# Carrying the first attention layer's softmax denominator inside the gathered feature rows: eight heads of 64 features plus a one, with the matching table, ring, matmul, evacuation and ELU layouts

A Trainium2 kernel in raw Bass, reviewed for correctness before it was run.

## The reference

~~~python
import numpy as np
import jax
import jax.numpy as jnp
def _softmax(x, axis=-1):
    return jax.nn.softmax(x, axis=axis)
def _gelu(x):
    return jax.nn.gelu(x, approximate=True)
def _silu(x):
    return jax.nn.silu(x)
def _sigmoid(x):
    return jax.nn.sigmoid(x)
def _layernorm(x, axis=-1, eps=1e-05):
    m = jnp.mean(x, axis=axis, keepdims=True)
    v = jnp.var(x, axis=axis, keepdims=True)
    return (x - m) / jnp.sqrt(v + eps)
def _scatter_add(tgt, idx, src, axis=0):
    return tgt.at[idx].add(src)
def _segment_sum(src, seg, n):
    return jax.ops.segment_sum(src, seg, n)
kernel_name = 'mk_gnn_preln_d2_gnn_r16_6123b6'
def setup_inputs(seed: int=0):
    np.random.seed(seed)
    _w = jnp.asarray
    def _rec_inputs():
        import jax
        import jax.numpy as jnp
        _gk = jax.random.key(seed)
        x = -0.0003713 + 1 * jax.random.normal(jax.random.fold_in(_gk, 1), (3125, 256), jnp.float32)
        src = jax.random.randint(jax.random.fold_in(_gk, 2), (100000,), 0, 3125, jnp.int32)
        dst = jax.random.randint(jax.random.fold_in(_gk, 3), (100000,), 0, 3125, jnp.int32)
        _o = jnp.argsort(dst, stable=True)
        src = src[_o]
        dst = dst[_o]
        edge_weight = jax.random.uniform(jax.random.fold_in(_gk, 12), (100000,), jnp.float32, 0.0, 0.999999)
        return (x, src, dst, edge_weight)
    x, src, dst, edge_weight = _rec_inputs()
    def _L0_gnn_setup():
        import jax, jax.numpy as jnp
        import numpy as np
        N_NODES = 3125
        N_EDGES = 50000
        NODE_DIM = 256
        HIDDEN_DIM = 256
        LN_EPS = 1e-05
        def _spmm(src, dst, w, x, n):
            return jax.ops.segment_sum(w[:, None] * x[src], dst, num_segments=n)
        def _layer_norm(x, g, b):
            mu = jnp.mean(x, -1, keepdims=True)
            var = jnp.mean(jnp.square(x - mu), -1, keepdims=True)
            return (x - mu) * jax.lax.rsqrt(var + LN_EPS) * g + b
        key = jax.random.key(seed)
        ks = jax.random.split(key, 8)
        d, h = (NODE_DIM, HIDDEN_DIM)
        return {'node_features': jax.random.normal(ks[0], (N_NODES, d), jnp.float32), 'src': jax.random.randint(ks[1], (N_EDGES,), 0, N_NODES, jnp.int32), 'dst': jax.random.randint(ks[2], (N_EDGES,), 0, N_NODES, jnp.int32), 'edge_weight': jax.random.uniform(ks[3], (N_EDGES,), jnp.float32), 'W1': jax.random.normal(ks[4], (d, h), jnp.float32) / np.sqrt(d), 'b1': jnp.zeros((h,), jnp.float32), 'g1': jnp.ones((h,), jnp.float32), 'be1': jnp.zeros((h,), jnp.float32), 'W2': jax.random.normal(ks[5], (h, h), jnp.float32) / np.sqrt(h), 'b2': jnp.zeros((h,), jnp.float32), 'g2': jnp.ones((h,), jnp.float32), 'be2': jnp.zeros((h,), jnp.float32), 'Wp': jax.random.normal(ks[6], (h, d), jnp.float32) / np.sqrt(h), 'bp': jnp.zeros((d,), jnp.float32)}
    _L0_gnn_all = _L0_gnn_setup()
    _L0_gnn_in = {k: v for k, v in _L0_gnn_all.items() if k in ('W1', 'b1', 'g1', 'be1', 'W2', 'b2', 'g2', 'be2', 'Wp', 'bp')}
    del _L0_gnn_all
    def _L1_gnn_setup():
        import jax, jax.numpy as jnp
        import numpy as np
        N_NODES = 625
        N_RAND_EDGES = 20000
        IN_DIM = 256
        HIDDEN = 64
        HEADS = 8
        OUT_DIM = 256
        NEG_SLOPE = 0.2
        def gat_conv(x, W, attn_l, attn_r, src, dst, n_nodes):
            H, D = attn_l.shape
            feat = (x @ W).reshape(n_nodes, H, D)
            el = jnp.einsum('nhd,hd->nh', feat, attn_l)
            er = jnp.einsum('nhd,hd->nh', feat, attn_r)
            e = jax.nn.leaky_relu(el[src] + er[dst], NEG_SLOPE)
            m = jax.ops.segment_max(e, dst, num_segments=n_nodes)
            ex = jnp.exp(e - m[dst])
            denom = jax.ops.segment_sum(ex, dst, num_segments=n_nodes)
            alpha = ex / denom[dst]
            out = jax.ops.segment_sum(alpha[:, :, None] * feat[src], dst, num_segments=n_nodes)
            return out.reshape(n_nodes, H * D)
        key = jax.random.key(seed)
        ks = jax.random.split(key, 9)
        h = jax.random.normal(ks[0], (N_NODES, IN_DIM), dtype=jnp.float32)
        src = jnp.concatenate([jax.random.randint(ks[1], (N_RAND_EDGES,), 0, N_NODES, dtype=jnp.int32), jnp.arange(N_NODES, dtype=jnp.int32)])
        dst = jnp.concatenate([jax.random.randint(ks[2], (N_RAND_EDGES,), 0, N_NODES, dtype=jnp.int32), jnp.arange(N_NODES, dtype=jnp.int32)])
        def glorot(k, shape):
            fan = shape[0] + shape[-1]
            s = jnp.sqrt(2.0 / fan).astype(jnp.float32)
            return jax.random.normal(k, shape, dtype=jnp.float32) * s
        W1 = glorot(ks[3], (IN_DIM, HEADS * HIDDEN))
        attn_l1 = glorot(ks[4], (HEADS, HIDDEN))
        attn_r1 = glorot(ks[5], (HEADS, HIDDEN))
        W2 = glorot(ks[6], (HEADS * HIDDEN, OUT_DIM))
        attn_l2 = glorot(ks[7], (1, OUT_DIM))
        attn_r2 = glorot(ks[8], (1, OUT_DIM))
        return {'h': h, 'W1': W1, 'attn_l1': attn_l1, 'attn_r1': attn_r1, 'W2': W2, 'attn_l2': attn_l2, 'attn_r2': attn_r2, 'src': src, 'dst': dst}
    _L1_gnn_all = _L1_gnn_setup()
    _L1_gnn_in = {k: v for k, v in _L1_gnn_all.items() if k in ('W1', 'attn_l1', 'attn_r1', 'W2', 'attn_l2', 'attn_r2')}
    del _L1_gnn_all
    return {'x': x, 'src': src, 'dst': dst, 'edge_weight': edge_weight, 'L0_gnn_W1': _L0_gnn_in['W1'], 'L0_gnn_b1': _L0_gnn_in['b1'], 'L0_gnn_g1': _L0_gnn_in['g1'], 'L0_gnn_be1': _L0_gnn_in['be1'], 'L0_gnn_W2': _L0_gnn_in['W2'], 'L0_gnn_b2': _L0_gnn_in['b2'], 'L0_gnn_g2': _L0_gnn_in['g2'], 'L0_gnn_be2': _L0_gnn_in['be2'], 'L0_gnn_Wp': _L0_gnn_in['Wp'], 'L0_gnn_bp': _L0_gnn_in['bp'], 'L1_gnn_W1': _L1_gnn_in['W1'], 'L1_gnn_attn_l1': _L1_gnn_in['attn_l1'], 'L1_gnn_attn_r1': _L1_gnn_in['attn_r1'], 'L1_gnn_W2': _L1_gnn_in['W2'], 'L1_gnn_attn_l2': _L1_gnn_in['attn_l2'], 'L1_gnn_attn_r2': _L1_gnn_in['attn_r2']}
def reference(x, src, dst, edge_weight, L0_gnn_W1, L0_gnn_b1, L0_gnn_g1, L0_gnn_be1, L0_gnn_W2, L0_gnn_b2, L0_gnn_g2, L0_gnn_be2, L0_gnn_Wp, L0_gnn_bp, L1_gnn_W1, L1_gnn_attn_l1, L1_gnn_attn_r1, L1_gnn_W2, L1_gnn_attn_l2, L1_gnn_attn_r2):
    import jax
    import jax.numpy as jnp
    def _L0_gnn_ref(node_features, src, dst, edge_weight, W1, b1, g1, be1, W2, b2, g2, be2, Wp, bp):
        import jax, jax.numpy as jnp
        import numpy as np
        N_NODES = 3125
        N_EDGES = 50000
        NODE_DIM = 256
        HIDDEN_DIM = 256
        LN_EPS = 1e-05
        def _spmm(src, dst, w, x, n):
            return jax.ops.segment_sum(w[:, None] * x[src], dst, num_segments=n)
        def _layer_norm(x, g, b):
            mu = jnp.mean(x, -1, keepdims=True)
            var = jnp.mean(jnp.square(x - mu), -1, keepdims=True)
            return (x - mu) * jax.lax.rsqrt(var + LN_EPS) * g + b
        n = node_features.shape[0]
        x = node_features
        for W, b, g, be in ((W1, b1, g1, be1), (W2, b2, g2, be2)):
            agg = _spmm(src, dst, edge_weight, x, n)
            h = (x + agg) @ W + b
            x = jax.nn.gelu(_layer_norm(h, g, be), approximate=False)
        return x @ Wp + bp
    def _L1_gnn_ref(h, W1, attn_l1, attn_r1, W2, attn_l2, attn_r2, src, dst):
        import jax, jax.numpy as jnp
        import numpy as np
        N_NODES = 625
        N_RAND_EDGES = 20000
        IN_DIM = 256
        HIDDEN = 64
        HEADS = 8
        OUT_DIM = 256
        NEG_SLOPE = 0.2
        def gat_conv(x, W, attn_l, attn_r, src, dst, n_nodes):
            H, D = attn_l.shape
            feat = (x @ W).reshape(n_nodes, H, D)
            el = jnp.einsum('nhd,hd->nh', feat, attn_l)
            er = jnp.einsum('nhd,hd->nh', feat, attn_r)
            e = jax.nn.leaky_relu(el[src] + er[dst], NEG_SLOPE)
            m = jax.ops.segment_max(e, dst, num_segments=n_nodes)
            ex = jnp.exp(e - m[dst])
            denom = jax.ops.segment_sum(ex, dst, num_segments=n_nodes)
            alpha = ex / denom[dst]
            out = jax.ops.segment_sum(alpha[:, :, None] * feat[src], dst, num_segments=n_nodes)
            return out.reshape(n_nodes, H * D)
        n = h.shape[0]
        x = gat_conv(h, W1, attn_l1, attn_r1, src, dst, n)
        x = jax.nn.elu(x)
        out = gat_conv(x, W2, attn_l2, attn_r2, src, dst, n)
        return out
    h = jnp.maximum(_layernorm(x, axis=-1), 0.0)
    x = x + _L0_gnn_ref(h, src, dst, edge_weight, L0_gnn_W1, L0_gnn_b1, L0_gnn_g1, L0_gnn_be1, L0_gnn_W2, L0_gnn_b2, L0_gnn_g2, L0_gnn_be2, L0_gnn_Wp, L0_gnn_bp)
    h = jnp.maximum(_layernorm(x, axis=-1), 0.0)
    x = x + _L1_gnn_ref(h, L1_gnn_W1, L1_gnn_attn_l1, L1_gnn_attn_r1, L1_gnn_W2, L1_gnn_attn_l2, L1_gnn_attn_r2, src, dst)
    return x
_drawn_inputs = setup_inputs
def setup_inputs(seed=0):
    import zlib
    import numpy as np
    out = dict(_drawn_inputs(seed))
    spreads = {'L0_gnn_b1': (0.0, 0.8),
     'L0_gnn_g1': (1.0, 0.2),
     'L0_gnn_be1': (0.0, 0.1),
     'L0_gnn_b2': (0.0, 0.8),
     'L0_gnn_g2': (1.0, 0.2),
     'L0_gnn_be2': (0.0, 0.1),
     'L0_gnn_bp': (0.0, 0.1)}
    factors = {'L1_gnn_attn_l1': 3.543,
     'L1_gnn_attn_r1': 8.0,
     'L1_gnn_attn_l2': 8.0,
     'L1_gnn_attn_r2': 8.0}
    for name, (base, spread) in spreads.items():
        noise = np.random.default_rng([zlib.crc32(name.encode()), seed]).standard_normal(out[name].shape)
        drawn = base * np.exp(spread * noise) if base else spread * noise
        out[name] = jnp.asarray(drawn.astype(out[name].dtype))
    for name, factor in factors.items():
        out[name] = (out[name] * factor).astype(out[name].dtype)
    return out
~~~

## The kernel before

This version passed the check below.

Parts that the change does not touch are left out, as marked.

~~~python
from contextlib import ExitStack
import concourse.bass as bass
from concourse import mybir
F32 = mybir.dt.float32
I32 = mybir.dt.int32
BF16 = mybir.dt.bfloat16
F8 = mybir.dt.float8e4
ALU = mybir.AluOpType
ACT = mybir.ActivationFunctionType
AX = mybir.AxisListType.X
P = 128
N = 3125
NB = 25
NP = NB * P
LAST = N - (NB - 1) * P
E = 100000
CH = 256
NC = 391
EP = NC * CH
J = EP // P
EFULL = (P - 1) * J
NS = E // CH + NB
N1 = EP // P
NS1 = E // P + NB
SLOT = 264
NG = (J + 15) // 16
GW = 20 * P
D = 256
BIG = 1.0e30
EPS = 1e-5
class Eng:
    def __init__(self, sem):
        self.sem, self.n, self.q, self.seen = sem, 0, [], {}
    def need(self, *toks):
        for t in toks:
            if t is None:
                continue
            sem, v = t
            if self.seen.get(id(sem), 0) < v:
                self.seen[id(sem)] = v
                self.q.append(lambda e, sem=sem, v=v: e.wait_ge(sem, v))
# ... lines 42 to 59 left out
        return self.sem, self.n
def program(nc, x, src, dst, ew, w1, b1, g1, be1, w2, b2, g2, be2, wp, bp,
            gw1, al1, ar1, gw2, al2, ar2, out):
    ctx = ExitStack()
    with ctx:
        def sb(name, shape, dt=F32):
            return ctx.enter_context(nc.sbuf_tensor(name, shape, dt))
        def psum(name, shape):
            return ctx.enter_context(nc.psum_tensor(name, shape, F32))
        def sem(name):
            return ctx.enter_context(nc.semaphore(name))
        def dram(name, shape, dt=F32):
            return nc.dram_tensor(name, shape, dt).ap()
        V, T, A, G, S = (Eng(sem(f"s_{n}")) for n in "vtags")
        lands = {}
        def land(name):
            if name not in lands:
                lands[name] = Landing(sem(f"l_{name}"))
            return lands[name]
        t0 = dram("t0", [NP, D])
        t1 = dram("t1", [NP, D])
        t2 = dram("t2", [NP, 2 * D])
        t3 = dram("t3", [NP, D])
        el_d = dram("el_d", [NP, 8])
        el2_d = dram("el2_d", [NP, 1])
        h_d = dram("h_d", [EP, 8])
        h2_d = dram("h2_d", [EP, 1])
        ex_d = dram("ex_d", [NC, P, 16])
        ex2_d = dram("ex2_d", [N1, P])
        tab_d = dram("tab_d", [N1, 3 * P], I32)
        edp_d = dram("edp_d", [EP + 2], I32)
        trlo_d = dram("trlo_d", [16 * NG, P], BF16)
        trhi_d = dram("trhi_d", [16 * NG, P], BF16)
        ot_d = dram("ot_d", [P, NG * GW], F8)
        a0 = sb("a0", [P, 13000])
        a1 = sb("a1", [P, NB, D])
        xres = sb("xres", [P, NB, D])
        a3 = sb("a3", [P, 6400])
        src_n = sb("src_n", [P, J], I32)
        dst_n = sb("dst_n", [P, J], I32)
        last = sb("last", [1, 3 * P], I32)
        negh = sb("negh", [P, J])
        negt = sb("negt", [P, J])
# ... lines 103 to 129 left out
        ends = sb("ends", [1, 2], I32)
        oh = sb("oh", [P, 4, 2, P])
        oht = sb("oht", [P, 2, P])
        exb = sb("exb", [P, 8, 16])
        yt = sb("yt", [P, 2, 512])
        stat = sb("stat", [P, NB, 6])
# ... lines 136 to 140 left out
        elr = sb("elr", [P, NB, 16])
        den = sb("den", [P, NB, 8])
        sidx = sb("sidx", [P, NB], I32)
        deg = sb("deg", [P, NB])
# ... lines 145 to 151 left out
        mp = [ps[:, 512 * i:512 * (i + 1)] for i in (6, 7)]
        def bc(ap, shape):
            return ap.to_broadcast(shape)
        c_i = G.do(lambda e: e.iota(iota[:, :], [[1, P]], base=0, channel_multiplier=0, allow_small_or_imprecise_dtypes=True))
# ... lines 156 to 183 left out
        d_x = land("x").go(S, lambda e: e.dma_start(xres[:, 0:half, :], x[0:half * P, :].rearrange("(b p) n -> p b n", p=P)))
        full = E // P
        for i, d in enumerate((src, dst, ew)):
            o = tab_d if i < 2 else tab_d.bitcast(F32)
            land("tab").go(S, lambda e, i=i, d=d, o=o: e.dma_start(o[0:full, P * i:P * (i + 1)], d[0:full * P].rearrange("(c k) -> c k", k=P)))
            lo_ = last[:, P * i:P * i + E - full * P]
            lo_ = lo_ if i < 2 else lo_.bitcast(F32)
            d_last = land("last").go(S, lambda e, d=d, lo_=lo_: e.dma_start(lo_, d[full * P:E].rearrange("(o n) -> o n", o=1)), m3)
        d_tab = land("tab").go(S, lambda e: e.dma_start(tab_d[full:N1, :], last[:, :]), d_last)
        d_src = nat(src_n, src, "src", m2)
        land("x").go(S, lambda e: e.dma_start(xres[:, half:NB - 1, :], x[half * P:(NB - 1) * P, :].rearrange("(b p) n -> p b n", p=P)))
# ... lines 195 to 225 left out
        GRP = 5
        def store(t, name, b, tok):
            if b % GRP == GRP - 1:
                return land(name).go(S, lambda e: e.dma_start(
# ... lines 230 to 233 left out
        SPLIT = 13
# ... lines 235 to 247 left out
        def plan(sh, n, top, o, ci, dep):
# ... lines 249 to 251 left out
            cmp = small[:, 128:128 + 24 * n].rearrange("p (k b) -> p k b", k=n)
            v = V.do(lambda e: e.tensor_tensor(cmp, bc(sio[:, 0:n].rearrange("p (k o) -> p k o", o=1), [P, n, 24]),
                                               bc(small[:, 65:65 + 24].rearrange("p (o b) -> p o b", o=1), [P, n, 24]),
                                               ALU.is_ge), v, c_s)
            bs, cs, nbs = (small[:, o + 8 * i:o + 8 * i + n] for i in range(3))
            v = V.do(lambda e: e.tensor_reduce(bs, cmp, AX, ALU.add), v)
            V.do(lambda e: e.tensor_scalar(nbs, bs, -128.0, None, ALU.mult), v)
            v = V.do(lambda e: e.tensor_tensor(cs, sio[:, 0:n], bs, ALU.subtract), v)
            v = V.do(lambda e: e.tensor_scalar(cs, cs, float(top - 1), None, ALU.min), v)
            return V.do(lambda e: e.tensor_copy(smalli[:, ci:ci + n], cs), v)
        v_ci = plan(7, 7, N1, 304, 60, v_cnt)
# ... lines 263 to 301 left out
        NR = 6
        ring_free = [None] * 8
        oh_free = [None] * 4
        ps_free = [None] * 3
        ex_free = [None] * 8
        regs = {}
# ... lines 308 to 325 left out
        def aggregate(table, W, acc, start, side=None, ahead=None, weights=None):
            def gather(s):
                return land(f"g{s % NR1}").go(G, lambda e: e.indirect_dma_start(
                    out=a3[:, SLOT * (s % NR1):SLOT * (s % NR1) + D], out_offset=None, in_=table,
                    in_offset=bass.IndirectOffsetOnAxis(ap=src1[:, s:s + 1], axis=0)), ring1[s % NR1], ahead or start, v_tab)
            early = [gather(s) for s in range(11)] if weights else []
# ... lines 332 to 334 left out
            for s in range(NS1):
                r, so = s % NR1, s % 8
                buf = a3[:, SLOT * r:SLOT * r + W]
                g_in = early[s] if s < len(early) else gather(s)
                o = oh[:, so // 2, so % 2, :]
                ok = V.do(lambda e, s=s, o=o: e.tensor_scalar(o, iota[:, :], dl1[:, s:s + 1], wsl[:, s:s + 1], ALU.is_equal, ALU.mult),
                          ready, c_i, oh1_free[so])
                if len(pend) == 4:
                    done = pend.pop(0)()
                pp = ps[:, 512 * (s % 6):512 * (s % 6) + W]
                t = T.do(lambda e, pp=pp, o=o, buf=buf: e.matmul(pp, o, buf, start=True, stop=True), ok, g_in, ps1_free[s % 6])
                ring1[r] = oh1_free[so] = t
                def evac(s=s, t=t, pp=pp):
                    def add(e):
                        b = block_of(e, s, br1)
                        d = acc[:, bass.ds(b * W, W)]
                        return e.tensor_tensor(d, d, pp, ALU.add)
                    tok = V.do(add, t, done, v_reg)
                    ps1_free[s % 6] = tok
                    return tok
                pend.append(evac)
                if side is not None and s % 2 == 0:
                    side(s // 2)
            for f in pend:
                done = f()
            return done
        def aggregate_heads(table, acc, start, ahead, before_last):
            F, W = 512, 520
            pend = []
            done = start
            for s in range(NS):
                r = s % NR
                buf = [a3[:, (2 * r + k) * 512:(2 * r + k) * 512 + F] for k in range(2)]
                q = s % 8
                x_in = land(f"ex{q}").go(S, lambda e, s=s, q=q: e.dma_start(
                        exb[:, q, :], ex_d[bass.ds(chunk_of(e, s), 1), :, :].rearrange("o p f -> (o p) f")), ex_free[q], start, v_slots2)
                for k in range(2):
                    g_in = land(f"g{r}").go(G, lambda e, s=s, k=k, buf=buf: e.indirect_dma_start(
                        out=buf[k], out_offset=None, in_=table,
                        in_offset=bass.IndirectOffsetOnAxis(ap=srci[:, k, s:s + 1], axis=0)), ring_free[r], ahead or start, v_slots2)
                if s == NR - 1:
                    before_last()
                so = s % 4
                oks = []
                for k in range(2):
                    o = oh[:, so, k, :]
                    a = A.do(lambda e, s=s, k=k: e.activation(oht[:, k, :], iota[:, :], ACT.Abs, bias=ndl[:, k, s:s + 1]),
                             v_slots2, c_i, oh_free[so])
                    ok = A.do(lambda e, k=k, o=o: e.activation(o, oht[:, k, :], ACT.Relu, bias=1.0, scale=-1.0), a)
                    oks.append(ok)
                for k in range(2):
                    bv = buf[k].rearrange("p (h d) -> p h d", h=8)
                    mk = V.do(lambda e, k=k, bv=bv, s=s: e.tensor_tensor(
                        bv, bv, bc(exb[:, s % 8, 8 * k:8 * k + 8].rearrange("p (h o) -> p h o", o=1), [P, 8, 64]), ALU.mult), g_in, x_in)
                    oks.append(mk)
                if len(pend) == 2:
                    done = pend.pop(0)()
                pp = pbig[s % 3]
                t = None
                for k in range(2):
                    t = T.do(lambda e, pp=pp, so=so, k=k, buf=buf: e.matmul(pp[:, 0:F], oh[:, so, k, :], buf[k], start=(k == 0), stop=(k == 1)),
                             *oks, g_in, ps_free[s % 3])
                for k in range(2):
                    rhs, off = exb[:, s % 8, 8 * k:8 * k + 8], 512
                    t = T.do(lambda e, pp=pp, so=so, k=k, rhs=rhs, off=off: e.matmul(
                        pp[:, 512:512 + W - off], oh[:, so, k, :], rhs, start=(k == 0), stop=(k == 1)), x_in)
                ring_free[r] = t
                oh_free[so] = t
                ex_free[s % 8] = t
                def evac(s=s, t=t, pp=pp):
                    def add(e):
                        b = block_of(e, s, br)
                        d = acc[:, bass.ds(b * W, W)]
                        return e.tensor_tensor(d, d, pp[:, 0:W], ALU.add)
                    tok = V.do(add, t, done, v_slots2)
                    ps_free[s % 3] = tok
                    return tok
                pend.append(evac)
            for f in pend:
                done = f()
            return done
        dn = [0]
        tfree, yfree = [None, None], {}
        pfree = [None] * 8
        def bank(i):
            return ps[:, 512 * i:512 * (i + 1)]
        def turn(inp, K, y, slot, dep, shift=0.0):
            i = dn[0] % 2
            dn[0] += 1
            for k in range(K):
                t = T.do(lambda e, k=k: e.transpose(tp[i][:, P * k:P * (k + 1)], inp[:, P * k:P * (k + 1)], ident[:, :]),
                         dep, c_id, tfree[i])
            c = A.do(lambda e: e.activation(y, tp[i][:, 0:P * K], ACT.Copy, bias=shift), t, yfree.get(slot))
            tfree[i] = c
            return c
        def multiply(y, slot, K, ws, Nc, dep, pb, extra=0, bias=None):
            for k in range(K):
                t = T.do(lambda e, k=k: e.matmul(bank(pb)[:, 0:Nc], y[:, P * k:P * (k + 1)], ws[:, k, 0:Nc],
                                                 start=(k == 0), stop=(k == K - 1 and bias is None)), dep, d_wt, pfree[pb])
            if bias is not None:
                t = T.do(lambda e: e.matmul(bank(pb)[:, 0:Nc], ones[0:1, :], bias, start=False, stop=True))
            if extra:
                for k in range(K):
                    t = T.do(lambda e, k=k: e.matmul(bank(1)[:, 0:extra], y[:, P * k:P * (k + 1)], ws[:, k, Nc:Nc + extra],
                                                     start=(k == 0), stop=(k == K - 1)), pfree[1])
            yfree[slot] = t
            return t
        def ysl(slot, K=2):
            return yt[:, :, :].rearrange("p u n -> p (u n)")[:, P * K * slot:P * K * (slot + 1)]
        a1f = a1[:, :, :].rearrange("p b n -> p (b n)")
# ... lines 445 to 456 left out
        def histogram(s):
# ... lines 458 to 462 left out
            g = s // 8
            j0, jn = 16 * g, min(16, J - 16 * g)
            u = g % 2
            v1 = V.do(lambda e: e.tensor_tensor(ohl[:, u, 0:jn, :], bc(iotab[:, :].rearrange("p (o d) -> p o d", o=1), [P, jn, P]),
                                                bc(lo[:, j0:j0 + jn].rearrange("p (j o) -> p j o", o=1), [P, jn, P]), ALU.is_equal),
                      c_ib, hst["v"], hst["free"][u])
            v2 = V.do(lambda e: e.tensor_tensor(ohh[:, u, 0:jn, 0:NB], bc(iotab[:, 0:NB].rearrange("p (o d) -> p o d", o=1), [P, jn, NB]),
                                                bc(hi[:, j0:j0 + jn].rearrange("p (j o) -> p j o", o=1), [P, jn, NB]), ALU.is_equal))
            for i in range(jn):
                t = T.do(lambda e, i=i: e.matmul(mp[0][:, 0:NB], ohl[:, u, i, :], ohh[:, u, i, 0:NB],
# ... lines 473 to 482 left out
        M = {}
# ... lines 484 to 495 left out
        def k_index():
            v = V.do(lambda e: e.tensor_scalar(small[:, 480:483], ioc[:, 1:4], 25.0, None, ALU.mult), c_ic)
            v = V.do(lambda e: e.tensor_tensor(small[:, 484:487], bc(pidx[:, :], [P, 3]), small[:, 480:483], ALU.is_ge), v, c_pi)
            v = V.do(lambda e: e.tensor_reduce(small[:, 488:489], small[:, 484:487], AX, ALU.add), v)
            M["k"] = V.do(lambda e: e.scalar_tensor_tensor(out=kidx[:, :], in0=small[:, 488:489], scalar=-25.0, in1=pidx[:, :],
                                                           op0=ALU.mult, op1=ALU.add), v)
        job(k_index)
        def fold(g, at, k, i, n, c, H):
            def f():
                v = V.do(lambda e: e.tensor_tensor(ftmp[:, 0:n], g[:, k, 0:n], at[:, i, :], ALU.mult), d_wt, d_att, M.get("f"))
                M["f"] = V.do(lambda e: e.tensor_reduce(g[:, k, c:c + H], ftmp[:, 0:n].rearrange("p (h d) -> p h d", h=H), AX, ALU.add), v)
            return f
# ... lines 508 to 578 left out
        def slots2(i, tab):
            def f():
# ... lines 581 to 586 left out
                for j in range(2):
                    for k in range(4):
                        t = T.do(lambda e, k=k, j=j: e.transpose(mp[1][:, P * k:P * (k + 1)], rf2[:, k, j:CH:2], ident[:, :]), v, M["t"])
                    if i:
                        M["t"] = V.do(lambda e, j=j: e.tensor_scalar(tab[:, j, :], mp[1][:, :], -1.0, None, ALU.mult), t)
                    else:
                        M["t"] = V.do(lambda e, j=j: e.tensor_copy(tab[:, j, :], mp[1][:, :]), t)
# ... lines 594 to 609 left out
        d_t0 = land("t0").sem, land("t0").n
        tok = aggregate(t0, D, a1f, d_t0, beside)
        v_slots2 = M["t"]
        v_xb, d_hz, v_pas, d_tr = hst["x"], M["hz"], M["pas"], M["tr"]
# ... lines 614 to 617 left out
        def where_edges_begin():
            T.do(lambda e: e.matmul(mp[0][:, 0:NB], ones[:, :], deg[:, :], start=True, stop=True), v_dg, pfree[6])
            t = T.do(lambda e: e.matmul(mp[1][:, 0:NB], upper[:, :], deg[:, :], start=True, stop=True), c_up, pfree[7])
            v = V.do(lambda e: e.tensor_copy(small[:, 0:NB], mp[0][:, 0:NB]), t)
            v = V.do(lambda e: e.tensor_tensor_scan(small[:, 32:32 + NB], ones[:, 0:NB], small[:, 0:NB], 0.0, ALU.mult, ALU.add), v)
            v = V.do(lambda e: e.tensor_tensor(small[:, 64:64 + NB], small[:, 32:32 + NB], small[:, 0:NB], ALU.subtract), v)
            v = V.do(lambda e: e.tensor_tensor(small[:, 64:64 + NB], small[:, 64:64 + NB], mp[1][:, 0:NB], ALU.add), v)
            v = V.do(lambda e: e.tensor_scalar(small[:, 96:96 + NB], deg[:, :], 0.0, 1.0e6, ALU.is_equal, ALU.mult), v)
            v = V.do(lambda e: e.tensor_tensor(small[:, 64:64 + NB], small[:, 64:64 + NB], small[:, 96:96 + NB], ALU.add), v)
            v = V.do(lambda e: e.tensor_copy(sidx[:, :], small[:, 64:64 + NB]), v)
            pfree[6] = pfree[7] = v
            return v
        def conv_stages(tok, ws, ib, last, R, lags, banks=(6, 7)):
            def turned(b):
                R["y", b] = turn(a1[:, b, :], 2, ysl(b % 2), b % 2, tok)
            held = len(banks) > 2
            def product(b):
                R["p", b] = multiply(ysl(b % 2), b % 2, 2, ws, D, R["y", b], banks[b % len(banks)], bias=vec[0:1, ib, :] if held else None)
            def bias(b):
                pb = banks[b % len(banks)]
                if held:
                    R["s", b] = scale(b, stats(b, bank(pb)[:, 0:D], R["p", b]))
                    return
                v = V.do(lambda e: e.tensor_tensor(hb[:, b, :], bank(pb)[:, 0:D], vec[:, ib, :], ALU.add), R["p", b])
                pfree[pb] = v
                R["s", b] = scale(b, stats(b, hb[:, b, :], v))
            def gelu(b):
                pb = banks[b % len(banks)]
                h = bank(pb)[:, 0:D] if held else hb[:, b, :]
                v = V.do(lambda e: e.scalar_tensor_tensor(out=hb[:, b, :], in0=h, scalar=nmu[:, b:b + 1], in1=vec[:, ib + 1, :],
                                                          op0=ALU.add, op1=ALU.mult), R["s", b])
                if held:
                    pfree[pb] = v
                v = V.do(lambda e: e.scalar_tensor_tensor(out=hb[:, b, :], in0=hb[:, b, :], scalar=rstd[:, b:b + 1], in1=vec[:, ib + 2, :],
                                                          op0=ALU.mult, op1=ALU.add), v)
                R["g", b] = A.do(lambda e: e.activation(a1[:, b, :], hb[:, b, :], ACT.Gelu), v)
                if last is not None:
                    store(last, "t1", b, R["g", b])
            return tuple(zip(lags, (turned, product, bias, gelu)))
        RB = {}
        pipeline(*conv_stages(tok, w1s, 0, t1, RB, (0, 2, 3, 5), (6, 7, 0, 1)))
        d_t1 = land("t1").sem, land("t1").n
        obb = a0[:, 6400:8960].bitcast(BF16).rearrange("p (u n) -> p u n", u=2)
# ... lines 661 to 666 left out
            if s % 8 != 4 or s // 8 >= NG:
                return
            g = s // 8
            u = g % 2
            l = land(f"ob{u}").go(S, lambda e: e.dma_start(obb[:, u, 0:16 * P], trlo_d[16 * g:16 * g + 16, :].rearrange("j e -> (j e)").rearrange(
                "(o n) -> o n", o=1).to_broadcast([P, 16 * P])), d_tr, otf["b"][u], v_ob)
            for t in range(4):
                l = land(f"ob{u}").go(S, lambda e, t=t: e.dma_start(
                    obb[25 * t:25 * t + 25, u, 16 * P:GW].rearrange("k (q e) -> k q e", e=P),
                    trhi_d[16 * g + t:16 * g + 16:4, :].rearrange("(o q) e -> o q e", o=1).to_broadcast([25, 4, P])))
            V.do(lambda e: e.tensor_scalar(obo[:, u, 0:16 * P], obb[:, u, 0:16 * P], pidx[:, :], None, ALU.is_equal, saturate=False), l, c_pi, otf["o"][u])
            v = V.do(lambda e: e.tensor_scalar(obo[:, u, 16 * P:GW], obb[:, u, 16 * P:GW], kidx[:, :], None, ALU.not_equal, saturate=False), M["k"])
            otf["b"][u] = v
            otf["o"][u] = land(f"oo{u}").go(S, lambda e: e.dma_start(ot_d[:, GW * g:GW * (g + 1)], obo[:, u, :]), v)
        T.need(M["f"])
        tok = aggregate(t1, D, a1f, d_t1, one_hots)
        v_sidx = M["sidx"]
        S.need(*otf["o"])
        V.need(*otf["o"])
        A.need(*otf["o"])
        R = {}
        stage = a3[:, 0:2048].rearrange("p (u n) -> p u n", n=512)
        sfree = [None] * 4
        def turn_w(b):
            R["yw", b] = turn(a1[:, b, :], 2, ysl(2), 2, R["g", b])
        def starts(H, b, er, hd, tok):
            return land(f"sc{H}").go(G, lambda e: e.indirect_dma_start(
                out=hd, out_offset=bass.IndirectOffsetOnAxis(ap=sidx[:, b:b + 1], axis=0), in_=er, in_offset=None,
                bounds_check=EP - 1, oob_is_err=False), tok, v_sidx, d_hz)
        def project(b):
            R["w", b] = multiply(ysl(2), 2, 2, wps, D, R["yw", b], 0)
        def residual(b):
            v = V.do(lambda e: e.tensor_tensor(xres[:, b, :], xres[:, b, :], bank(0)[:, 0:D], ALU.add), R["w", b], v_xb)
            pfree[0] = v
            R["n", b] = scale(b, stats(b, xres[:, b, :], v))
        def second_norm(b):
            R["h", b] = norm(b, a1[:, b, :], xres[:, b, :], ACT.Relu, R["n", b])
        def turn_f(b):
            R["yf", b] = turn(a1[:, b, :], 2, ysl(3), 3, R["h", b])
        def features(b):
            R["f", b] = multiply(ysl(3), 3, 2, gw1s, 512, R["yf", b], 2 + b % 2, 16)
        def keep_features(b):
            t = R["f", b]
            u = b % 4
            c = A.do(lambda e: e.activation(stage[:, u, :], bank(2 + b % 2), ACT.Copy), t, sfree[u])
            R["e"] = V.do(lambda e: e.tensor_copy(elr[:, b, :], bank(1)[:, 0:16]), t)
            pfree[2 + b % 2], pfree[1] = c, R["e"]
            R["sc"] = starts(8, b, elr[:, b, 8:16], h_d, R["e"])
            sfree[u] = land(f"st{u}").go(S, lambda e: e.dma_start(t2[b * P:(b + 1) * P, :], stage[:, u, :]), c)
        pipeline(*conv_stages(tok, w2s, 3, None, R, (0, 1, 2, 4)), (5, turn_w), (6, project), (7, residual),
                 (9, second_norm), (10, turn_f), (11, features), (12, keep_features))
        c = R["e"]
        d_el = land("el").go(S, lambda e: e.dma_start(el_d.rearrange("(b p) h -> p b h", p=P), elr[:, :, 0:8]), c)
        t2_ready = list(sfree)
        for u in range(4):
            ring_free[u] = sfree[u]
        t2_land = c
        def sweep(o, x, f, h, init, back=False, c0=0, c1=J):
            st = -1 if back else 1
            return lambda *dep: V.do(lambda e: e.tensor_tensor_scan(
                o[:, c0:c1, h][:, ::st], f[:, c0:c1][:, ::st], x[:, c0:c1, h][:, ::st], init, ALU.add, ALU.max), *dep)
        def carry(o, H, ways, dep):
            last = None
            t1_ = {}
            for w in ways:
                col = o[:, 0 if w else J - 1, :]
                t1_[w] = T.do(lambda e, w=w, col=col: e.transpose(mp[w][0:H, 0:P], col, ident[:, :]), dep)
            for w in ways:
                a = slice(None, None, -1 if w else 1)
                dst_ = ct[0:H, 1, 0:P] if w else ct[0:H, 0, 1:P + 1]
                t1_[w] = V.do(lambda e, w=w, a=a, dst_=dst_: e.tensor_tensor_scan(
                    dst_[:, a], pas[0:H, w, :][:, a], mp[w][0:H, 0:P][:, a], -BIG, ALU.add, ALU.max), t1_[w], v_pas)
            for w in ways:
                c = ct[0:H, 1, 1:P + 1] if w else ct[0:H, 0, 0:P]
# ... lines 741 to 745 left out
        def lookup(H, elv, el_sb, groups, dep, more):
            el = el_sb.rearrange("p b h -> p h b")
            W = H * NB
# ... lines 749 to 755 left out
            NU = 4
            ot = a3[:, 3840:3840 + 640 * NU].bitcast(F8).rearrange("p (u n) -> p u n", u=NU)
            nb = small[:, 0:2 * W].bitcast(BF16).rearrange("p (t h b) -> p t h b", t=4, h=H)
            v_t = V.do(lambda e: e.tensor_scalar(nb, bc(ident[:, 0:100].rearrange("p (t o b) -> p t o b", t=4, o=1), [P, 4, H, NB]),
                                                 -BIG, None, ALU.mult), v_t)
            nbf = small[:, 0:2 * W].bitcast(BF16).rearrange("p (t w) -> p t w", t=4)
            per, stride = (4, 256) if H == 8 else (16, 32)
            of, pf = [dep] * NU, [v_t] * 3
            cnt, t_last = [0], [None]
            def part(g, u, q, m, l):
                b = cnt[0] % 3
                cnt[0] += 1
                pp = pbig[b][:, 0:per * stride].rearrange("p (t w) -> p t w", w=stride)
                for i in range(m):
                    c = (q + i) // 4
                    T.do(lambda e, i=i, c=c: e.matmul(pp[:, i, 0:W], ot[0:100, u, 16 * P + P * c:16 * P + P * (c + 1)],
                                                      nbf[0:100, (q + i) % 4, :], start=True, stop=False), l, v_t, pf[b])
                    for k in range(3):
                        t = T.do(lambda e, i=i, k=k: e.matmul(pp[:, i, 0:W], ot[:, u, (q + i) * P:(q + i + 1) * P], tbl[:, k, 0:W],
                                                              start=False, stop=(k == 2)))
                j0 = 16 * g + q
                of[u] = t_last[0] = t
                pf[b] = V.do(lambda e: e.tensor_reduce(elv[:, j0:j0 + m, :], pp[:, 0:m, 0:W].rearrange("p t (h d) -> p t h d", d=NB), AX, ALU.max), t)
            def group(g):
                jn = min(16, J - 16 * g)
                u = g % NU
                l = land(f"ot{u}").go(S, lambda e: e.dma_start(ot[:, u, :], ot_d[:, GW * g:GW * (g + 1)]), of[u])
                for q in range(0, jn, per):
                    part(g, u, q, min(per, jn - q), l)
                    if more and more[0][0] <= 16 * g + q:
                        more.pop(0)[1]()
# ... lines 787 to 789 left out
        def attention(H, eld, elsem, el_sb, hd, exd_flat, d, groups, look):
# ... lines 791 to 794 left out
            K = {}
# ... lines 796 to 806 left out
            def leaky_part(c0, c1):
                def f():
                    x, y = c0 * H, c1 * H
                    v = V.do(lambda e: e.tensor_tensor(flat[0][:, x:y], flat[0][:, x:y], flat[1][:, x:y], ALU.add),
                             K["e", False, H - 1], *K.get("done", (V.n and (V.sem, V.n),)))
                    K["lk"] = V.do(lambda e: e.scalar_tensor_tensor(out=flat[0][:, x:y], in0=flat[0][:, x:y], scalar=0.2, in1=flat[0][:, x:y],
                                                                    op0=ALU.mult, op1=ALU.max), v)
                return f
            def el_sweep(h, c0, c1):
                def f():
                    ini = fv[:, c0 - 1, h:h + 1] if c0 else -BIG
                    K["f", h] = sweep(fv, elv, negh, h, ini, False, c0, c1)(K.get(("f", h)), K["lk"])
                return f
            later(32 if H == 8 else 0, heads_in)
# ... lines 821 to 846 left out
            for h in range(H):
                v = sweep(fv, fv, negt, h, -BIG, True)(v)
            v = carry(fv, H, (0, 1), v)
            for h in range(H):
                v2 = sweep(fv, fv, negh, h, cin[:, 0, h:h + 1])(v)
            for h in range(H):
                v = sweep(fv, fv, negt, h, cin[:, 1, h:h + 1], True)(v2)
            v2 = v
            hf = J * H // 2
            for x, y in ((0, hf), (hf, J * H)):
                v = V.do(lambda e, x=x, y=y: e.tensor_tensor(flat[2][:, x:y], flat[0][:, x:y], flat[2][:, x:y], ALU.subtract), v2)
                a = A.do(lambda e, x=x, y=y: e.activation(flat[2][:, x:y], flat[2][:, x:y], ACT.Exp), v)
                l = land(f"exs{H}").go(S, lambda e, x=x, y=y: e.dma_start(exd_flat[:, x:y], flat[2][:, x:y]), a)
            return l, K["lk"], (g, t_end), v
        S.need(c)
        d_ex, v_lk, v_free, v_sub = attention(8, el_d, d_el, elr[:, :, 0:8], h_d,
                            ex_d.rearrange("c p f -> (c p f)").rearrange("(p n) -> p n", p=P), R["sc"], 36, t2_land)
        acc1 = a0[:, :]
        z = V.do(lambda e: e.memset(acc1[:, 0:6400], 0.0), v_sub)
        G.need(*t2_ready, *v_free)
        tok = aggregate_heads(t2, acc1, d_ex, v_free[0], lambda: V.need(G.do(lambda e: e.memset(acc1[:, 6400:], 0.0), v_lk)))
        a13 = acc1.rearrange("p (b w) -> p b w", w=520)
        v = V.do(lambda e: e.tensor_scalar(den[:, :, :], a13[:, :, 512:520], 1e-30, None, ALU.max), tok)
        v = V.do(lambda e: e.reciprocal(den[:, :, :], den[:, :, :]), v)
        etmp = a3[:, 0:4096].rearrange("p (u n) -> p u n", n=512)
        v0 = v
        R = {}
        out_banks = (6, 7, 0, 1)
        def elu(b):
            u = 2 * (b % 4)
            full = a13[:, b, 0:512]
            blk = full.rearrange("p (h d) -> p h d", h=8)
            v = V.do(lambda e: e.tensor_tensor(blk, blk, bc(den[:, b, :].rearrange("p (h o) -> p h o", o=1), [P, 8, 64]), ALU.mult), v0)
            v = V.do(lambda e: e.tensor_scalar(etmp[:, u, :], full, 0.0, None, ALU.min), v)
            R["x", b] = A.do(lambda e: e.activation(etmp[:, u + 1, :], etmp[:, u, :], ACT.Exp), v)
        def turn2(b):
            R["y", b] = turn(a13[:, b, 0:512], 4, ysl(b % 2, 4), b % 2, R["o", b], -1.0)
        def elu2(b):
            u = 2 * (b % 4)
            full = a13[:, b, 0:512]
            R["o", b] = V.do(lambda e: e.scalar_tensor_tensor(out=full, in0=full, scalar=0.0, in1=etmp[:, u + 1, :], op0=ALU.max, op1=ALU.add), R["x", b])
        def product2(b):
            R["p", b] = multiply(ysl(b % 2, 4), b % 2, 4, gw2s, D + 2, R["y", b], out_banks[b % 4])
        def keep2(b):
            t = R["p", b]
            pb = out_banks[b % 4]
            a = A.do(lambda e: e.activation(a1[:, b, :], bank(pb)[:, 0:D], ACT.Copy), t)
            R["c"] = pfree[pb] = A.do(lambda e: e.activation(elr[:, b, 0:2], bank(pb)[:, D:D + 2], ACT.Copy), t)
            R["sc"] = starts(1, b, elr[:, b, 1:2], h2_d, R["c"])
            store(t3, "t3", b, a)
        pipeline((0, elu), (1, elu2), (2, turn2), (4, product2), (6, keep2))
        c = R["c"]
        d_t3 = land("t3").sem, land("t3").n
        d_el2 = land("el2").go(S, lambda e: e.dma_start(el2_d.rearrange("(b p) h -> p b h", p=P), elr[:, :, 0:1], allow_slow_non_contiguous=True), c)
        V.need(d_t3, c)
        G.need(c)
        d_ex2, v_lk, v_free, v_sub = attention(1, el2_d, d_el2, elr[:, :, 0:1], h2_d,
                             ex2_d.rearrange("c p -> (c p)").rearrange("(p n) -> p n", p=P), R["sc"], 45, d_t3)
        acc2 = a0[:, 0:NB * 257]
        z = V.do(lambda e: e.memset(acc2, 0.0), v_sub, v_lk)
        S.need(d_t3)
        G.need(d_t3, *v_free)
        V.do(lambda e: e.memset(a3[:, 0:SLOT * NR1].rearrange("p (r w) -> p r w", w=SLOT)[:, :, D:D + 1], 1.0), *v_free)
        xrow = a0[:, 8000:8896].rearrange("p (k w) -> p k w", k=7)
        def edge_weights():
            for k in range(7):
                r_in = land("rows").go(G, lambda e, k=k: e.indirect_dma_start(
                    out=xrow[:, k, :], out_offset=None, in_=ex2_d,
                    in_offset=bass.IndirectOffsetOnAxis(ap=smalli[:, 60 + k:61 + k], axis=0)), d_ex2)
            return to_slots(lambda k: xrow[:, k, :], r_in, wsl)
        tok = aggregate(t3, D + 1, acc2, z, ahead=v_free[0], weights=edge_weights)
        a23 = acc2.rearrange("p (b w) -> p b w", w=257)
        v = V.do(lambda e: e.tensor_scalar(deg[:, :], a23[:, :, 256], 1e-30, None, ALU.max), tok)
        v = V.do(lambda e: e.reciprocal(deg[:, :], deg[:, :]), v)
        v0 = v
        for b in range(NB):
            v = V.do(lambda e, b=b: e.scalar_tensor_tensor(out=a1[:, b, :], in0=a23[:, b, 0:D], scalar=deg[:, b:b + 1], in1=xres[:, b, :],
                                                           op0=ALU.mult, op1=ALU.add), v0)
            if b < NB - 1 and b % 6 == 5:
                land("out").go(S, lambda e, b=b: e.dma_start(out[(b - 5) * P:(b + 1) * P, :].rearrange("(b p) n -> p b n", p=P),
# ... lines 927 to 945 left out
_INS = ["x", "src", "dst", "edge_weight", "L0_gnn_W1", "L0_gnn_b1", "L0_gnn_g1", "L0_gnn_be1", "L0_gnn_W2", "L0_gnn_b2",
        "L0_gnn_g2", "L0_gnn_be2", "L0_gnn_Wp", "L0_gnn_bp", "L1_gnn_W1", "L1_gnn_attn_l1", "L1_gnn_attn_r1", "L1_gnn_W2",
        "L1_gnn_attn_l2", "L1_gnn_attn_r2"]
_OUTS = [((N, D), "float32")]
def kernel(**inputs):
# ... lines 951 to 956 left out
    for name in _INS:
        a = _np.ascontiguousarray(inputs[name])
        arrays[f"in_{name}_dram"] = a
        args.append(nc.dram_tensor(f"in_{name}_dram", a.shape, _mybir.dt.from_np(a.dtype), kind="ExternalInput").ap())
    for i, (shape, dtype) in enumerate(_OUTS):
        dt = _mybir.dt.from_np(_np.dtype(dtype))
        args.append(nc.dram_tensor(f"out_{i}_dram", shape, dt, kind="ExternalOutput").ap())
# ... lines 964 to 968 left out
~~~

## The change

Each row of the feature table `t2` grows from 512 to 520 columns, so that every head holds 64 features followed by a constant one. Multiplying a gathered row by the edge weights then produces the weighted features and the weights themselves, and two matmul pairs of 260 columns replace the 512-column pair and the narrow 8-column pair. The accumulator is read as 25 blocks of 8 heads by 65, with column 64 as the denominator. ELU now puts its result in a packed scratch tile that the transposes read, and the second layer's lookup split moves from 45 to 44 groups.

~~~diff
--- before.py
+++ after.py
@@ -77,9 +77,9 @@
                 lands[name] = Landing(sem(f"l_{name}"))
             return lands[name]
         t0 = dram("t0", [NP, D])
         t1 = dram("t1", [NP, D])
-        t2 = dram("t2", [NP, 2 * D])
+        t2 = dram("t2", [NP, 520])
         t3 = dram("t3", [NP, D])
         el_d = dram("el_d", [NP, 8])
         el2_d = dram("el2_d", [NP, 1])
         h_d = dram("h_d", [EP, 8])
@@ -358,14 +358,14 @@
             for f in pend:
                 done = f()
             return done
         def aggregate_heads(table, acc, start, ahead, before_last):
-            F, W = 512, 520
+            W = 520
             pend = []
             done = start
             for s in range(NS):
                 r = s % NR
-                buf = [a3[:, (2 * r + k) * 512:(2 * r + k) * 512 + F] for k in range(2)]
+                buf = [a3[:, (2 * r + k) * W:(2 * r + k + 1) * W] for k in range(2)]
                 q = s % 8
                 x_in = land(f"ex{q}").go(S, lambda e, s=s, q=q: e.dma_start(
                         exb[:, q, :], ex_d[bass.ds(chunk_of(e, s), 1), :, :].rearrange("o p f -> (o p) f")), ex_free[q], start, v_slots2)
                 for k in range(2):
@@ -384,29 +384,28 @@
                     oks.append(ok)
                 for k in range(2):
                     bv = buf[k].rearrange("p (h d) -> p h d", h=8)
                     mk = V.do(lambda e, k=k, bv=bv, s=s: e.tensor_tensor(
-                        bv, bv, bc(exb[:, s % 8, 8 * k:8 * k + 8].rearrange("p (h o) -> p h o", o=1), [P, 8, 64]), ALU.mult), g_in, x_in)
+                        bv, bv, bc(exb[:, s % 8, 8 * k:8 * k + 8].rearrange("p (h o) -> p h o", o=1), [P, 8, 65]), ALU.mult), g_in, x_in)
                     oks.append(mk)
                 if len(pend) == 2:
                     done = pend.pop(0)()
                 pp = pbig[s % 3]
                 t = None
-                for k in range(2):
-                    t = T.do(lambda e, pp=pp, so=so, k=k, buf=buf: e.matmul(pp[:, 0:F], oh[:, so, k, :], buf[k], start=(k == 0), stop=(k == 1)),
-                             *oks, g_in, ps_free[s % 3])
-                for k in range(2):
-                    rhs, off = exb[:, s % 8, 8 * k:8 * k + 8], 512
-                    t = T.do(lambda e, pp=pp, so=so, k=k, rhs=rhs, off=off: e.matmul(
-                        pp[:, 512:512 + W - off], oh[:, so, k, :], rhs, start=(k == 0), stop=(k == 1)), x_in)
+                for u in range(2):
+                    for k in range(2):
+                        t = T.do(lambda e, pp=pp, so=so, k=k, u=u, buf=buf: e.matmul(
+                            pp[:, 512 * u:512 * u + 260], oh[:, so, k, :], buf[k][:, 260 * u:260 * (u + 1)], start=(k == 0), stop=(k == 1)),
+                            *oks, g_in, ps_free[s % 3])
                 ring_free[r] = t
                 oh_free[so] = t
                 ex_free[s % 8] = t
                 def evac(s=s, t=t, pp=pp):
                     def add(e):
                         b = block_of(e, s, br)
                         d = acc[:, bass.ds(b * W, W)]
-                        return e.tensor_tensor(d, d, pp[:, 0:W], ALU.add)
+                        d = d.rearrange("p (u w) -> p u w", u=2)
+                        return e.tensor_tensor(d, d, pp.rearrange("p (u w) -> p u w", u=2)[:, :, 0:260], ALU.add)
                     tok = V.do(add, t, done, v_slots2)
                     ps_free[s % 3] = tok
                     return tok
                 pend.append(evac)
@@ -684,9 +683,10 @@
         S.need(*otf["o"])
         V.need(*otf["o"])
         A.need(*otf["o"])
         R = {}
-        stage = a3[:, 0:2048].rearrange("p (u n) -> p u n", n=512)
+        stage = a3[:, 0:2080].rearrange("p (u n) -> p u n", n=520)
+        v_st = V.do(lambda e: e.memset(a3[:, 0:2080].rearrange("p (u w) -> p u w", w=65)[:, :, 64:65], 1.0), tok)
         sfree = [None] * 4
         def turn_w(b):
             R["yw", b] = turn(a1[:, b, :], 2, ysl(2), 2, R["g", b])
         def starts(H, b, er, hd, tok):
@@ -707,9 +707,10 @@
             R["f", b] = multiply(ysl(3), 3, 2, gw1s, 512, R["yf", b], 2 + b % 2, 16)
         def keep_features(b):
             t = R["f", b]
             u = b % 4
-            c = A.do(lambda e: e.activation(stage[:, u, :], bank(2 + b % 2), ACT.Copy), t, sfree[u])
+            c = A.do(lambda e: e.activation(stage[:, u, :].rearrange("p (h w) -> p h w", w=65)[:, :, 0:64],
+                                            bank(2 + b % 2).rearrange("p (h w) -> p h w", w=64), ACT.Copy), t, sfree[u], v_st)
             R["e"] = V.do(lambda e: e.tensor_copy(elr[:, b, :], bank(1)[:, 0:16]), t)
             pfree[2 + b % 2], pfree[1] = c, R["e"]
             R["sc"] = starts(8, b, elr[:, b, 8:16], h_d, R["e"])
             sfree[u] = land(f"st{u}").go(S, lambda e: e.dma_start(t2[b * P:(b + 1) * P, :], stage[:, u, :]), c)
@@ -864,28 +865,29 @@
         acc1 = a0[:, :]
         z = V.do(lambda e: e.memset(acc1[:, 0:6400], 0.0), v_sub)
         G.need(*t2_ready, *v_free)
         tok = aggregate_heads(t2, acc1, d_ex, v_free[0], lambda: V.need(G.do(lambda e: e.memset(acc1[:, 6400:], 0.0), v_lk)))
-        a13 = acc1.rearrange("p (b w) -> p b w", w=520)
-        v = V.do(lambda e: e.tensor_scalar(den[:, :, :], a13[:, :, 512:520], 1e-30, None, ALU.max), tok)
+        a13 = acc1.rearrange("p (b h w) -> p b h w", h=8, w=65)
+        v = V.do(lambda e: e.tensor_scalar(den[:, :, :], a13[:, :, :, 64], 1e-30, None, ALU.max), tok)
         v = V.do(lambda e: e.reciprocal(den[:, :, :], den[:, :, :]), v)
         etmp = a3[:, 0:4096].rearrange("p (u n) -> p u n", n=512)
         v0 = v
         R = {}
         out_banks = (6, 7, 0, 1)
         def elu(b):
             u = 2 * (b % 4)
-            full = a13[:, b, 0:512]
-            blk = full.rearrange("p (h d) -> p h d", h=8)
+            blk = a13[:, b, :, 0:64]
+            lo_ = etmp[:, u, :].rearrange("p (h d) -> p h d", h=8)
             v = V.do(lambda e: e.tensor_tensor(blk, blk, bc(den[:, b, :].rearrange("p (h o) -> p h o", o=1), [P, 8, 64]), ALU.mult), v0)
-            v = V.do(lambda e: e.tensor_scalar(etmp[:, u, :], full, 0.0, None, ALU.min), v)
+            v = V.do(lambda e: e.tensor_scalar(lo_, blk, 0.0, None, ALU.min), v, R.get(("y", b - 4)))
             R["x", b] = A.do(lambda e: e.activation(etmp[:, u + 1, :], etmp[:, u, :], ACT.Exp), v)
-        def turn2(b):
-            R["y", b] = turn(a13[:, b, 0:512], 4, ysl(b % 2, 4), b % 2, R["o", b], -1.0)
         def elu2(b):
             u = 2 * (b % 4)
-            full = a13[:, b, 0:512]
-            R["o", b] = V.do(lambda e: e.scalar_tensor_tensor(out=full, in0=full, scalar=0.0, in1=etmp[:, u + 1, :], op0=ALU.max, op1=ALU.add), R["x", b])
+            blk = a13[:, b, :, 0:64]
+            o, x = (etmp[:, u + i, :].rearrange("p (h d) -> p h d", h=8) for i in range(2))
+            R["o", b] = V.do(lambda e: e.scalar_tensor_tensor(out=o, in0=blk, scalar=0.0, in1=x, op0=ALU.max, op1=ALU.add), R["x", b])
+        def turn2(b):
+            R["y", b] = turn(etmp[:, 2 * (b % 4), :], 4, ysl(b % 2, 4), b % 2, R["o", b], -1.0)
         def product2(b):
             R["p", b] = multiply(ysl(b % 2, 4), b % 2, 4, gw2s, D + 2, R["y", b], out_banks[b % 4])
         def keep2(b):
             t = R["p", b]
@@ -900,9 +902,9 @@
         d_el2 = land("el2").go(S, lambda e: e.dma_start(el2_d.rearrange("(b p) h -> p b h", p=P), elr[:, :, 0:1], allow_slow_non_contiguous=True), c)
         V.need(d_t3, c)
         G.need(c)
         d_ex2, v_lk, v_free, v_sub = attention(1, el2_d, d_el2, elr[:, :, 0:1], h2_d,
-                             ex2_d.rearrange("c p -> (c p)").rearrange("(p n) -> p n", p=P), R["sc"], 45, d_t3)
+                             ex2_d.rearrange("c p -> (c p)").rearrange("(p n) -> p n", p=P), R["sc"], 44, d_t3)
         acc2 = a0[:, 0:NB * 257]
         z = V.do(lambda e: e.memset(acc2, 0.0), v_sub, v_lk)
         S.need(d_t3)
         G.need(d_t3, *v_free)
~~~

## The check

The check is the build for the chip, then a run in the instruction-level simulator with its race detector on. The run must end, and the outputs must be finite and agree with the reference within bounds. The ways it can end:

A. it passes
B. a data race: two accesses to the same memory (SBUF, PSUM or DRAM) that nothing orders, a PSUM bank conflict among them
C. a semaphore race: a wait that different increments can meet, or an increment or clear that is not ordered with a wait and can change what the wait sees
D. deadlock or hang: instructions wait on each other for ever, whether the build finds the cycle, the simulator stops, or the run times out
E. NaN or inf turns up in an output or on the way
F. wrong values: finite, but they differ from the reference by more than the check allows
G. a read of memory that was never written or still holds another tile's data, or an access out of bounds
H. the build refuses the kernel: no space, an operand or instruction that the hardware rules do not allow, or a check of the builder such as low-precision accumulation
I. the chip stops the program with an error

## The review, before the run

**Stage buffer and the ones.**
- `stage` covers `a3[:, 0:2080]`, four slots of 520. The memset view has 2080/65 = 32 columns, which is 4 slots by 8 heads.
- The memset waits on `tok`, the last add of the `t1` aggregation. That add waited on the last matmul, and every matmul waited on its gather, so no gather or PE read of `a3` is still open.
- ScalarE writes only `[:, :, 0:64]` and waits on `v_st` and `sfree[u]`. The store waits on `c`, so VectorE, ScalarE and DMA are chained. The ones survive slot reuse because ScalarE never writes column 64.
- All 25 blocks store 520 columns, so no part of `t2` stays unwritten.

**Gather ring.**
- The last slot ends at 12 × 520 = 6240, inside 6400.
- The ring overlaps `ot` (3840 to 6400) and `stage`. `G.need(*t2_ready, *v_free)` covers both before the first gather.
- Both gathers of a trip share `g{r}`, and consumers wait for the later token, as before.

**Scaling and matmul.**
- `bv` becomes [128, 8, 65] and the broadcast matches. The ones column becomes the edge weight.
- The PE no longer reads `exb`. `ex_free[...] = t` is still safe, because the matmuls wait on `mk`, which waits on `x_in`.
- Each `u` targets its own bank: columns 0 to 259 and 512 to 771. `start` at k=0 therefore clears only its own group. Both pairs wait on `ps_free[s % 3]`.

**Evacuation.**
- `pp.rearrange(..., u=2)` needs a 1024-wide `pbig`. The lookup already takes `pbig[b][:, 0:per * stride]` with 4 × 256 = 1024, and three of those fit below banks 6 and 7.
- The accumulator slice splits as 2 × 260 and stays contiguous, so column 65h + 64 lines up with `a13[:, b, h, 64]`. The width check is 25 × 8 × 65 = 13000.
- Nodes with no edges give 0 × 1e30 = 0, as before.

**ELU scratch.**
- The result now stays in `etmp[:, 2*(b%4)]` until the PE transposes it. The next writer is `elu(b+4)`, which waits on `R.get(("y", b - 4))`, the ScalarE copy issued after those transposes.
- In the pipeline, `turn2(b-4)` runs at step b-2 and `elu(b)` at step b, so the key exists and no wait cycle forms.
- `elu2` overwrites the Exp input only after `R["x", b]`. Exp for b+4 follows a VectorE token later than `elu2(b)`.
- The packed tile keeps the old 512-column order for `gw2s`, and the -1 shift is still in the copy.
- `etmp` and `ot` share 3840 to 4096. That slot is read by `elu2(23)`, and `ot` loads wait on `d_t3`, which lies downstream.

**Instruction forms.** The new operands have at most two free dimensions. Strided PSUM reads across two banks were already used in the lookup. Moving widths are 260, under 512. No matmul is written over a bank boundary.

**44 groups.** The lookup now covers 704 columns instead of 720. The count is a parameter, and the first layer already runs with 36. The remaining columns must be handled by code not shown.

**Least trust.** The place deserving least trust is who else uses `a3[:, 0:2080]` in the omitted lines. The ones are set once, before the second convolution pipeline. If `hb` lived in `a3`, its writes would erase them and the denominators would be wrong. `obb` starting at 6400 = 25 × 256 in `a0` suggests that `hb` lies in `a0` too.

The 32 extra columns (2048 to 2080) could also meet lookup scratch while a `t2` store is in flight, since the lookup starts from `c` and not from the store's landing. The only visible lookup buffer in `a3` starts at 3840.

Chances: A 83%, B 5%, C 1%, D 1%, E 1%, F 5%, G 1%, H 3%, I 0%.

Forecast: A

## The result

The version passed the check.

## Which parts matter

Each of these was run through the same check:

- the change without its part at lines 81 to 81 (from `t2 = dram("t2", [NP, 2 * D])`) of the kernel before: was refused by the build ("AssertionError: in_.size() = 66560, out.size() = 65536 in_.shape = (128, 520), out.shape = (128, 512) /   line 935, in _: S.replay(e) /   line 52, in replay: f(e)")

## Why

**The table and its stores.** `stage[:, u, :]` is now 520 wide, and `t2 = dram("t2", [NP, 520])` matches it. This is the one part a run isolates. With `t2` left at `2 * D`, the build stops with `in_.size() = 66560, out.size() = 65536`, which is 128 × 520 against 128 × 512. A half-done widening was therefore caught before any simulation.

**The ones.** `v_st` writes column 64 of 32 groups of 65, which is four stage slots by eight heads. It waits on `tok`, the last add of the previous aggregation, so no earlier gather or matmul still uses that part of `a3`. The ScalarE copy waits on `v_st` and `sfree[u]` and writes only `[:, :, 0:64]`, so the ones last through all 25 blocks. A copy over the full 65 columns, or another writer in that range, would corrupt the denominators. The pass argues against any such writer in the lines left out.

**Numbers of the denominator.** `mk` multiplies the one by the edge weight, so column 64 becomes the weight that the old 8-column matmul read from `exb`. The PE no longer reads `exb`, yet `ex_free[s % 8] = t` remains safe. The matmuls wait on `*oks`, which holds `mk`, and `mk` waits on `x_in`.

**PSUM.** The two groups write columns 0 to 259 and 512 to 771, in separate banks, so the `start` of one does not clear the other. The evacuation reads `pp.rearrange("p (u w) -> p u w", u=2)[:, :, 0:260]`, which matches those offsets when `pbig` is 1024 wide. Keeping the old `pp[:, 0:W]` would have read columns 260 to 511, which no new matmul writes (not run). `ps_free[s % 3]` orders the next matmuls after the add.

**Ring.** Twelve buffers of 520 end at column 6240, inside the 6400 of `a3`.

**Accumulator layout.** 25 × 8 × 65 is 13000, the width of `a0`, and the two halves of 260 lie next to each other in `d`. Column 65h + 64 is then the denominator of head h, which `a13[:, :, :, 64]` reads.

**ELU scratch.** This is the new reuse hazard. `elu2` leaves its result in `etmp[:, 2 * (b % 4), :]`, and the PE transposes read it there. The next writer of block b − 4's slot, `elu(b)`, waits on `R.get(("y", b - 4))`, the ScalarE copy that follows those transposes. `turn2(b - 4)` is emitted at step b − 2 and `elu(b)` at step b, so the token exists. `need` skips `None`, so a lag long enough to emit `turn2(b - 4)` after `elu(b)` would have dropped the wait silently and could have let VectorE overwrite data the PE still reads (not run). Inside a block, `elu2` overwrites the Exp input only after `R["x", b]`.

**Not settled.** Only the table width was run apart from the rest. The change from 45 to 44 groups acts through lines left out, so the pass shows that it is allowed in this version but not why it was wanted. No run removes `v_st` from the copy's waits or `("y", b - 4)` from `elu`.

## On a chip

A simulator pass leaves open how ScalarE's `Exp` compares on silicon: the Trainium skill's page "ScalarE: Activation LUTs" reports measured errors of up to 165 ULP, and nothing shown compares a chip run of this kernel with the reference. Whether 2080-byte rows and two 260-column matmul pairs are faster than the old form is also open, since nothing shown times either version.

## The review in hindsight

The forecast was right. The deciding step was following the ELU result to its new home: "The next writer is `elu(b+4)`, which waits on `R.get(("y", b - 4))`", together with the step count showing that `turn2(b-4)` runs two steps earlier. That closed the only place where the change adds a cross-engine reader to a reused buffer. The bank offsets, the 25 × 8 × 65 width and the ring end at 6240 were worked out with numbers and hold.

The two open points, where `hb` lives and what shares columns 2048 to 2080, depend on lines left out. The review said so and gave them small chances, and the pass is consistent with that.

One small gap is that the review did not say what orders the first `etmp` writes after the aggregation's ring in the same part of `a3`. The answer is printed: `v0` descends from `tok`, whose last add waits on the last matmul. The arrangement is as it was before the change.

## What to carry to other kernels

When a row grows, follow its width through every holder: the DRAM table, staging slot, ring slot, broadcast shape, PSUM columns and accumulator view. In the run with the old table width the build caught the size mismatch between the store's two sides; the other holders were not tried that way.
When an intermediate result moves into a rotating scratch tile, find its new last reader, check that the next writer waits on that reader, and count pipeline steps to be sure the token already exists when a lookup such as `R.get` may return nothing.
When one matmul group is split in two, put the halves in different PSUM banks or handle the start flag with care: the Trainium skill's PSUM page says that a starting matmul clears the written-bits of the whole bank on the quadrants it writes.
